# Graph attention over sorted edges followed by a top-2 mixture-of-experts feed-forward

A Trainium2 kernel in raw Bass, and a series of changes to it. Each change is traced through the code, then its result is given.

The kernel sorts the edges by the node that they are summed into, in padded groups of 512 slots, stores key and value rows in DRAM, and then runs one loop over the groups. In that loop the sync queue loads records into a ring of four, GpSimd gathers key/value rows, the tensor engine forms queries, keys and segment sums, and the vector and scalar engines form the scores, keep a running segment maximum and rescale `acc`. After the last group the vector engine divides by the softmax denominator, adds the residual to `xs`, normalizes twice and picks two experts per node. Rows are scattered to expert tiles in DRAM, passed through a two-layer feed-forward with GELU, gathered back and combined. Each engine has its own instruction stream, and explicit semaphores with per-group, per-tile or per-block counts order all of them.

## The inputs

The reference program's inputs, by name, type and shape:

~~~text
x: float32 [3125, 256]
src: int32 [50000]
dst: int32 [50000]
edge_attr_18: float32 [50000, 18]
L0_gnn_Wqkv: float32 [256, 512]
L0_gnn_bqkv: float32 [512]
L0_gnn_Wk_rpe: float32 [18, 128]
L0_gnn_bk_rpe: float32 [128]
L0_gnn_Wq_rpe: float32 [18, 128]
L0_gnn_bq_rpe: float32 [128]
L0_ffn_gamma: float32 [256]
L0_ffn_beta: float32 [256]
L0_ffn_Wr: float32 [256, 8]
L0_ffn_br: float32 [8]
L0_ffn_W1: float32 [8, 256, 512]
L0_ffn_b1: float32 [8, 512]
L0_ffn_W2: float32 [8, 512, 256]
L0_ffn_b2: float32 [8, 256]
~~~

## The kernel

This version passes the check below. Parts that the changes do not touch are left out, as marked.

~~~python
from contextlib import ExitStack
import concourse.bass as bass
from concourse import mybir
P = 128
ALU = mybir.AluOpType
ACT = mybir.ActivationFunctionType
F32 = mybir.dt.float32
BF16 = mybir.dt.bfloat16
I32 = mybir.dt.int32
U32 = mybir.dt.uint32
AX_X = mybir.AxisListType.X
LOW = -1.0e30
LN_EPS = 1e-5
DEN_EPS = 1e-16
def ge(engine, sem, count):
    if isinstance(count, int) and count <= 0:
        return
    engine.wait_ge(sem, count)
def wait_turn(engine, turn, sems, others=(), steps=1):
    count = engine.snap(turn)
    for sem in sems:
        engine.wait_ge(sem, count + (steps - 1) if steps > 1 else count)
    for sem, other in others:
        ge(engine, sem, other)
    engine.reg_add(turn, turn, steps)
def gnn_ffn(nc, x, src, dst, edge_attr, Wqkv, bqkv, Wk_rpe, bk_rpe, Wq_rpe, bq_rpe,
            gamma, beta, Wr, br, W1, b1, W2, b2, out):
    N, DIM = x.shape
    E, NA = edge_attr.shape
    DH = Wk_rpe.shape[1]
    D = 8
    H = DH // D
    DV = DIM // H
    SCALE = float(D) ** -0.5
    PARTS = 3
    KW = PARTS * DH // 2
    KV = KW + DIM
    KD = DIM // P
    NX, _, HID = W1.shape
    MH = HID // P
    NB = -(-N // P)
    TAIL = N - (NB - 1) * P
    SHIFT = 7
    EP = 125
    EC = E // EP
    TB = 8
    NBATCH = EC // TB
    assert EP * EC == E and NBATCH * TB == EC and NBATCH == 2 * NB
    G = 4
    GS = G * P
    GSHIFT = GS.bit_length() - 1
    NG = (E + NB * (GS - 1)) // GS
    RING = 4
    NG = -(-NG // RING) * RING
    NSLOT = NG * GS
    F_T, F_S, F_B, F_EA = 0, 1, 2, 3
    AUG = NA + 1
    STK = 6 * AUG
    RW = F_EA + STK // 2
    LEAD = G
    DVA = DV + 1
    AW = H * DVA
    PADG = 16
    assert (NSLOT // P) % PADG == 0 and STK % 2 == 0 and STK <= P
    TOP = 2
    CB = 5
    NCH = NB // CB
    NC = NB * TOP
    NT = (NC * P + NX * (P - 1)) // P
    TR = 3
    BR = 3 * NX
    HB = HID + DIM
    assert NCH * CB == NB and NT % TR == 0 and NT <= P and NX == 8
    kv_dram = nc.dram_tensor("kv_table", (N, KV), F32, kind="Internal").ap()
    rec_dram = nc.dram_tensor("sorted_edges", (NSLOT + LEAD, RW), F32, kind="Internal").ap()
    routed_dram = nc.dram_tensor("routed_rows", (NT * P, DIM), F32, kind="Internal").ap()
    results_dram = nc.dram_tensor("expert_results", (NT * P, DIM), F32, kind="Internal").ap()
    rec_groups = rec_dram[LEAD:LEAD + NSLOT, :].rearrange("(g p j) r -> g p (j r)", p=P, j=G)
    rec_before = rec_dram[0:NSLOT, :].rearrange("(g p j) r -> g p (j r)", p=P, j=G)
    B_S = (G - 1) * RW + F_S
    rec_fill = rec_dram[0:NSLOT, :].rearrange("(f p j) r -> f p (j r)", p=P, j=PADG)
    with ExitStack() as ctx:
        where = [ctx]
        def sb(name, shape, dt=F32):
            return where[0].enter_context(nc.sbuf_tensor(name, shape, dt))
        def sem(name):
            return ctx.enter_context(nc.semaphore(name))
        bank = [ctx.enter_context(nc.psum_tensor(f"bank{n}", [P, 512], F32)) for n in range(8)]
# ... lines 89 to 152 left out
        where[0] = attn
        rec = [sb(f"rec{n}", [P, G, RW]) for n in range(RING)]
        before = [sb(f"before{n}", [P, 1]) for n in range(RING)]
        kv = [sb(f"kv{n}", [P, G, KV]) for n in range(RING)]
        oh = [sb(f"oh{n}", [P, G, P], BF16) for n in range(2)]
        oh32 = [sb(f"ohw{n}", [P, G, P]) for n in range(RING)]
        new = [sb(f"new{n}", [P, G]) for n in range(2)]
        ohT = [sb(f"ohT{n}", [P, GS], BF16) for n in range(2)]
        eaT = [sb(f"eaT{n}", [STK, GS], BF16) for n in range(2)]
        pen = [sb(f"pen{n}", [H, GS + 1]) for n in range(RING)]
        ke = sb("ke", [P, G, DH])
        prod = sb("prod", [P, G, DH])
        cc = [sb(f"cc{n}", [P, G, H]) for n in range(2)]
# ... lines 166 to 191 left out
        hb = sb("hb", [BR, HB])
        hbres = [sb(f"hbres{n}", [BR, HB]) for n in range(2)]
        hbpart = [sb(f"hbpart{n}", [BR, HB], BF16) for n in range(PARTS)]
        row = sb("row", [BR, 1])
        rowm = sb("rowm", [BR, 4])
        rowexp = sb("rowexp", [BR, 1])
        den = sb("den", [P, CB * H])
        att = sb("att", [P, CB * DIM])
        bst = sb("bst", [P, CB, 6])
        cmv = sb("cmv", [P, CB, 2])
        cstd = sb("cstd", [P, CB])
        crstd = sb("crstd", [P, CB])
        xnT = sb("xnT", [P, KD, CB * P])
# ... lines 205 to 230 left out
        yg = [sb(f"yg{n}", [P, TOP, DIM]) for n in range(CB)]
        ffn.close()
        names = """in_src in_x in_ea in_w in_small consts identb_ready a_ready onehot hist totals tot_sb base_mm chain base_ready blk_ready
            pad_ready pad_done lnchain normed xT_done xT_copied qkv_done table_ready kv_stored moments
            loB_ready loB_used sbc_done loBT_ready cnt_chain cnt_ready lk_done within_ready within_ready pos_chain pos_ready recb_ready
            scat0 scat1
            rec_ready0 rec_ready1 rec_ready2 rec_ready3 kv_ready0 kv_ready1 kv_ready2 kv_ready3 oh_ready new_ready  tr_oh tr_ea tr_s oh32_ready oht_copied eat_copied pen_ready
            wstk recb_const e1_ready e2_ready eres_ready e3_ready lead_done qk_chain qkp1 qkp2 qkp3 qtab_ready
            qk_done ke_ready prod_done c_ready ct_done fw_ready sm_ready  dbuf_ready smt_done diff_ready dT_ready
            f_done fac_ready w_exp w_ready seg_done acc_scaled acc_done init_ready
            ex_w ex_small hb_raw rowc hb_chain hbst_ready prep prep_act norm_ready hnT_done xnT_ready logit_done router router_ready
            route route_pe route_act slot_ready filled zrows_ready sent0 xt_ready0 xt_ready1 xt_ready2 tx_done xt_copied sel_ready
            h_done gelu_done th_done hT_copied y_done y_copied stored0 stored1 stored2
            yg_ready0 yg_ready1 yg_ready2 yg_ready3 yg_ready4 combined out_done""".split()
        S = {}
        for n in names:
            if n not in S:
                S[n] = sem(n)
        ROUTE = 34
        PREP, HALF = 6 * CB + 7, 2 * CB + 5
        block = ctx.enter_context(nc.Block())
        def batches(engine, body):
            body(0, 0)
            body(1, 1)
            with engine.Fori(2, NBATCH - 2, 2) as i:
                body(i, 0)
                body(i + 1, 1)
            body(NBATCH - 2, 0)
            body(NBATCH - 1, 1)
        def groups(engine, body):
            for k in range(RING):
                body(k, k, 0)
            with engine.Fori(1, NG // RING - 1) as i:
                for k in range(RING):
                    body(RING * i + k, k, i)
            for k in range(RING):
                body(NG - RING + k, k, NG // RING - 1)
# ... lines 268 to 275 left out
        def after_sort(engine):
            engine.wait_ge(S["scat0"], 8 * TB * NBATCH)
            engine.wait_ge(S["scat1"], 8 * TB * NBATCH)
            engine.wait_ge(S["kv_stored"], 32 * NB)
            engine.wait_ge(S["wstk"], 2 * PARTS + 5)
            engine.wait_ge(S["qtab_ready"], NB)
            engine.wait_ge(S["pos_ready"], NBATCH)
        @block.sync
        def _(sp):
            sp.dma_start(s_i[:, :], src.rearrange("(p c) -> p c", c=EC)).then_inc(S["in_src"], 16)
            sp.dma_start(t_i[:, :], dst.rearrange("(p c) -> p c", c=EC)).then_inc(S["in_ea"], 16)
            sp.dma_start(xs[:, 0:NB - 1, :], x[0:(NB - 1) * P, :].rearrange("(b p) d -> p b d", p=P)).then_inc(S["in_x"], 16)
            sp.wait_ge(S["init_ready"], 2)
            sp.dma_start(xs[0:TAIL, NB - 1, :], x[(NB - 1) * P:N, :]).then_inc(S["in_x"], 16)
            sp.dma_start(Wqkv_s[:, :, :], Wqkv.rearrange("(k p) n -> p k n", p=P)).then_inc(S["in_w"], 16)
            sp.dma_start(bias[:, :], bqkv.partition_broadcast(P)).then_inc(S["in_w"], 16)
# ... lines 292 to 296 left out
                sp.dma_start(wraw[r + NA:r + AUG, 0:DH], bq_rpe.rearrange("(a n) -> a n", a=1)).then_inc(S["in_small"], 16)
                sp.dma_start(wraw[r + NA:r + AUG, DH:2 * DH], bk_rpe.rearrange("(a n) -> a n", a=1)).then_inc(S["in_small"], 16)
            sp.wait_ge(S["pad_ready"], 4)
            for f in range(NSLOT // P // PADG):
                sp.dma_start(rec_fill[f], padrec[:, :, :].rearrange("p j r -> p (j r)")).then_inc(S["pad_done"], 16)
            sp.dma_start(rec_dram[NSLOT:NSLOT + LEAD, :], padrec[0:LEAD, 0, :]).then_inc(S["pad_done"], 16)
            for k in range(KD):
                sp.dma_start(W1s[:, k, :].rearrange("p (e h) -> p e h", h=HID),
                             W1[:, k * P:(k + 1) * P, :].rearrange("e p h -> p e h")).then_inc(S["ex_w"], 16)
            with sp.Fori(0, NB - 1) as t:
                sp.wait_ge(S["qkp3"], t + 1)
                sp.dma_start(kv_dram[bass.ds(t * P, P), KW:KV], kvrow[:, :]).then_inc(S["kv_stored"], 16)
                sp.dma_start(kv_dram[bass.ds(t * P, P), 0:KW].bitcast(BF16).rearrange("n (a c) -> n a c", c=DH),
                             qkp[:, :, DH:2 * DH]).then_inc(S["kv_stored"], 16)
            sp.wait_ge(S["qkp3"], NB)
            sp.dma_start(kv_dram[(NB - 1) * P:N, KW:KV], kvrow[0:TAIL, :]).then_inc(S["kv_stored"], 16)
            sp.dma_start(kv_dram[(NB - 1) * P:N, 0:KW].bitcast(BF16).rearrange("n (a c) -> n a c", c=DH),
                         qkp[0:TAIL, :, DH:2 * DH]).then_inc(S["kv_stored"], 16)
            after_sort(sp)
            def load_records(g, k, i):
                ge(sp, S["new_ready"], g - RING + 1)
                ge(sp, S["oh_ready"], g - RING + 1)
                ge(sp, S["tr_ea"], g - RING + 1)
                ge(sp, S[f"kv_ready{k}"], i * 16 * G)
                for tile, source, a, b in ((rec[k][:, :, :].rearrange("p j r -> p (j r)"), rec_groups, 0, G * RW),
                                           (before[k][:, :], rec_before, B_S, B_S + 1)):
                    one = source[g][:, a:b] if isinstance(g, int) else source[bass.ds(g, 1)].rearrange("g p r -> (g p) r")[:, a:b]
                    sp.dma_start(tile, one, allow_slow_non_contiguous=True).then_inc(S[f"rec_ready{k}"], 16)
            groups(sp, load_records)
            sp.wait_ge(S["acc_done"], NG)
            for n in range(PARTS):
                sp.dma_start(hb[n * NX:(n + 1) * NX, 0:HID], b1).then_inc(S["hb_raw"], 16)
                sp.dma_start(hb[n * NX:(n + 1) * NX, HID:HB], b2).then_inc(S["hb_raw"], 16)
            sp.dma_start(gamT[:, :], gamma.rearrange("(k p) -> p k", p=P), allow_slow_non_contiguous=True).then_inc(S["ex_small"], 16)
            sp.dma_start(betT[:, :], beta.rearrange("(k p) -> p k", p=P), allow_slow_non_contiguous=True).then_inc(S["ex_small"], 16)
            sp.dma_start(Wr_s[:, :, :], Wr.rearrange("(k p) e -> p k e", p=P)).then_inc(S["ex_small"], 16)
            sp.dma_start(br_s[:, :], br.partition_broadcast(P)).then_inc(S["ex_small"], 16)
            for m in range(MH):
                sp.dma_start(W2s[:, m, :].rearrange("p (e d) -> p e d", d=DIM),
                             W2[:, m * P:(m + 1) * P, :].rearrange("e p d -> p e d")).then_inc(S["ex_w"], 16)
            sp.wait_ge(S["zrows_ready"], 1)
            sp.dma_start(routed_dram.rearrange("(t p) d -> p t d", p=P), zrows[:, None, :].to_broadcast([P, NT, DIM]))\
                .then_inc(S["filled"], 16)
            sp.wait_ge(S["sent0"], 16 * NC)
            sp.wait_ge(S["route"], ROUTE)
            def load_tile(t, k, i):
                ge(sp, S["tx_done"], t - TR + 1)
                sp.dma_start(xt[k][:, :], routed_dram[bass.ds(t * P, P), :]).then_inc(S[f"xt_ready{k}"], 16)
            def store_tile(t, k):
                sp.wait_ge(S["y_copied"], t + 1)
                sp.dma_start(results_dram[bass.ds(t * P, P), :], yt[k][:, :]).then_inc(S[f"stored{k}"], 16)
            def load_store(t, k, i):
                load_tile(t, k, i)
                if not isinstance(t, int) or t >= TR:
                    store_tile(t - TR, k)
# ... lines 352 to 354 left out
            for c in range(NCH):
# ... lines 356 to 358 left out
                sp.dma_start(out[first * P:(first + blocks) * P, :].rearrange("(b p) d -> p b d", p=P),
                             xs[:, first:first + blocks, :]).then_inc(S["out_done"], 16)
            sp.dma_start(out[(NB - 1) * P:N, :], xs[0:TAIL, NB - 1, :]).then_inc(S["out_done"], 16)
            sp.wait_ge(S["out_done"], 16 * (NCH + 1))
        @block.gpsimd
        def _(pool):
# ... lines 365 to 367 left out
            nc.gpsimd.iota(iota[:, :], [[1, P]], base=0, channel_multiplier=0,
                           allow_small_or_imprecise_dtypes=True).then_inc(S["consts"], 1)
            nc.gpsimd.memset(ident[:, :], 0.0).then_inc(S["consts"], 1)
            nc.gpsimd.memset(lower[:, :], 1.0).then_inc(S["consts"], 1)
            nc.gpsimd.memset(upper[:, :], 1.0).then_inc(S["consts"], 1)
            nc.gpsimd.memset(ones[:, :], 1.0).then_inc(S["consts"], 1)
            nc.gpsimd.iota(gid[:, :], [[1, NG]], base=0, channel_multiplier=0,
                           allow_small_or_imprecise_dtypes=True).then_inc(S["consts"], 1)
            pool.wait_ge(S["consts"], 6)
            nc.gpsimd.affine_select(out=ident[:, :], in_=ident[:, :], compare_op=ALU.not_equal, fill=1.0, base=0,
                                    pattern=[[-1, P]], channel_multiplier=1).then_inc(S["consts"], 1)
            nc.gpsimd.affine_select(out=lower[:, :], in_=lower[:, :], compare_op=ALU.is_gt, fill=0.0, base=0,
                                    pattern=[[-1, P]], channel_multiplier=1).then_inc(S["consts"], 1)
            nc.gpsimd.affine_select(out=upper[:, :], in_=upper[:, :], compare_op=ALU.is_gt, fill=0.0, base=0,
                                    pattern=[[1, P]], channel_multiplier=-1).then_inc(S["consts"], 1)
            nc.gpsimd.memset(zrows[:, :], 0.0).then_inc(S["zrows_ready"], 1)
            nc.gpsimd.memset(padrec[:, :, :], 0.0).then_inc(S["pad_ready"], 1)
            pool.wait_ge(S["pad_ready"], 1)
# ... lines 386 to 390 left out
            for n in range(2):
                parts = recb[n][:, :, F_EA:RW].bitcast(BF16).rearrange("p j (b a) -> p j b a", a=AUG)
                nc.gpsimd.memset(parts[:, :, 0:4:3, NA:AUG], 1.0).then_inc(S["recb_const"], 1)
                nc.gpsimd.memset(parts[:, :, 5:6, NA:AUG], 1.0).then_inc(S["recb_const"], 1)
            for n, first in enumerate((3 * AUG, 5 * AUG)):
                nc.gpsimd.affine_select(out=wmask[:, n:n + 1], in_=wmask[:, n:n + 1], compare_op=ALU.is_ge, fill=0.0,
                                        base=-first, pattern=[[0, 1]], channel_multiplier=1).then_inc(S["recb_const"], 1)
            pool.wait_ge(S["pad_done"], 16 * (NSLOT // P // PADG + 1))
            def scatter(i, k):
                if isinstance(i, int):
                    pool.wait_ge(S["pos_ready"], i + 1)
                    pool.wait_ge(S["recb_ready"], i + 1)
                    pool.wait_ge(S["e3_ready"], i + 1)
                else:
                    wait_turn(pool, batch_turn, [S["pos_ready"], S["recb_ready"], S["e3_ready"]])
                for j in range(TB):
                    nc.gpsimd.indirect_dma_start(
# ... lines 408 to 411 left out
            def gather(g, k, i):
                if isinstance(g, int):
                    pool.wait_ge(S[f"rec_ready{k}"], 32 * i + 32)
                    ge(pool, S["qk_done"], g - RING + 1)
                    ge(pool, S["w_ready"], g - RING + 1)
                else:
                    wait_turn(pool, group_turn, [S["qk_done"], S["w_ready"]], [(S[f"rec_ready{k}"], 32 * i + 32)])
                for j in range(G):
                    nc.gpsimd.indirect_dma_start(
                        kv[k][:, j, :], None, kv_dram,
                        bass.IndirectOffsetOnAxis(rec[k][:, j, F_T:F_T + 1].bitcast(I32), 0)).then_inc(S[f"kv_ready{k}"], 16)
            groups(pool, gather)
            pool.wait_ge(S["acc_done"], NG)
            nc.gpsimd.iota(row[:, :], [[0, 1]], base=0, channel_multiplier=1,
                           allow_small_or_imprecise_dtypes=True).then_inc(S["rowc"], 1)
            nc.gpsimd.memset(rowm[:, :], 1.0).then_inc(S["rowc"], 1)
            nc.gpsimd.memset(tzero[:, :], 0.0).then_inc(S["rowc"], 1)
            nc.gpsimd.memset(inner1[:, :, :], 1.0).then_inc(S["rowc"], 1)
            pool.wait_ge(S["rowc"], 4)
            nc.gpsimd.memset(inner1[:, :, 0:1], 0.0).then_inc(S["rowc"], 1)
            for n in range(2):
                nc.gpsimd.affine_select(out=rowm[:, n:n + 1], in_=rowm[:, n:n + 1], compare_op=ALU.is_ge, fill=0.0,
                                        base=-(n + 1) * NX, pattern=[[0, 1]], channel_multiplier=1).then_inc(S["rowc"], 1)
            pool.wait_ge(S["filled"], 16)
            pool.wait_ge(S["slot_ready"], 1)
            for c in range(NC):
                nc.gpsimd.indirect_dma_start(routed_dram, bass.IndirectOffsetOnAxis(slot[:, c:c + 1], 0),
                                             hn[:, c // TOP, :], None).then_inc(S["sent0"], 16)
            for k in range(TR):
                pool.wait_ge(S[f"stored{k}"], 16 * (NT // TR))
            for b in range(NB):
                ge(pool, S["combined"], TOP * (b - CB + 1))
# ... lines 444 to 448 left out
        def _(dve):
            V = nc.vector
            prep_turn, router_turn = dve.alloc_register("prep_turn"), dve.alloc_register("router_turn")
            dve.reg_mov(prep_turn, PREP + 1)
            dve.reg_mov(router_turn, 1)
            V.memset(acc[:, :], 0.0).then_inc(S["init_ready"], 1)
            V.memset(xs[:, NB - 1, :], 0.0).then_inc(S["init_ready"], 1)
            V.memset(zrow[:, :], 0.0).then_inc(S["init_ready"], 1)
            dve.wait_ge(S["in_src"], 16)
# ... lines 458 to 466 left out
            dve.wait_ge(S["consts"], 9)
            V.tensor_copy(identb[:, :], ident[:, :]).then_inc(S["identb_ready"], 1)
            V.tensor_copy(iotab[:, :], iota[:, :]).then_inc(S["identb_ready"], 1)
            a_cols = loBT[0][0:EP, 4:8, 0:100]
# ... lines 471 to 474 left out
            for a in range(4):
                w = EC // 4
                V.tensor_tensor(hiA[:, a * w:(a + 1) * w, :], iota[0:EP, None, 0:NB].to_broadcast([EP, w, NB]),
                                loBT[0][0:EP, 4 + a, 0:100, None].to_broadcast([EP, w, NB]), ALU.is_equal).then_inc(S["a_ready"], 1)
            def onehot(i, k):
                first = i * TB
                cols = b_f[:, first:first + TB] if isinstance(i, int) else b_f[:, bass.ds(first, TB)]
                return V.tensor_tensor(loB[k][:, :, :], iota[0:EP, None, :].to_broadcast([EP, TB, P]),
                                       cols.unsqueeze(2).to_broadcast([EP, TB, P]), ALU.is_equal)
            def pass1(i, k):
                ge(dve, S["hist"], i - 1)
                onehot(i, k).then_inc(S["onehot"], 1)
# ... lines 487 to 520 left out
            def normalize(t):
                ge(dve, S["xT_done"], t)
                V.tensor_scalar(xl[:, :], xs[:, bass.ds(t, 1), :].rearrange("p a d -> p (a d)"),
                                negmean[:, bass.ds(t, 1)], rstd[:, bass.ds(t, 1)],
                                ALU.add, ALU.mult).then_inc(S["normed"], 1)
            def projected(t):
                dve.wait_ge(S["qkv_done"], t + 1)
                ge(dve, S["kv_stored"], 32 * t)
                V.tensor_tensor(kvrow[:, :], bank[7][:, 2 * DH:2 * DH + DIM], bias[:, 2 * DH:2 * DH + DIM], ALU.add)
                V.tensor_tensor(qk32[:, :], bank[7][:, 0:2 * DH], bias[:, 0:2 * DH], ALU.add).then_inc(S["table_ready"], 1)
            def second_rest(t):
                dve.wait_ge(S["qkp1"], t + 1)
                V.tensor_tensor(qkres[:, :], qk32[:, :], qkp[:, 0, :], ALU.subtract).then_inc(S["qk_chain"], 1)
            def third_rest(t):
                dve.wait_ge(S["qkp2"], t + 1)
                V.tensor_tensor(qkp[:, 2, :], qkres[:, :], qkp[:, 1, :], ALU.subtract).then_inc(S["qkp3"], 1)
            def lo_onehot(i, k):
                ge(dve, S["loB_used"], i - 1)
                onehot(i, k).then_inc(S["loB_ready"], 1)
# ... lines 540 to 546 left out
            def after_first_part(i, k):
                raw = ea_raw[:, bass.ds(i * (TB * NA), TB * NA)].rearrange("p (j a) -> p j a", a=NA)
                parts = recb[k][:, :, F_EA:RW].bitcast(BF16).rearrange("p j (b a) -> p j b a", a=AUG)
                dve.wait_ge(S["e1_ready"], i + 1)
                V.tensor_tensor(eres[k][:, :, :], raw, parts[:, :, 0, 0:NA], ALU.subtract).then_inc(S["eres_ready"], 1)
            def third_part(i, k):
                parts = recb[k][:, :, F_EA:RW].bitcast(BF16).rearrange("p j (b a) -> p j b a", a=AUG)
                dve.wait_ge(S["e2_ready"], i + 1)
                V.tensor_tensor(parts[:, :, 2, 0:NA], eres[k][:, :, :], parts[:, :, 1, 0:NA], ALU.subtract)\
                    .then_inc(S["e3_ready"], 1)
# ... lines 557 to 621 left out
            def starts(g, k, i):
                dve.wait_ge(S[f"rec_ready{k}"], 32 * i + 32)
                ge(dve, S["tr_s"], g - 1)
                V.tensor_tensor(new[k % 2][:, 1:G], rec[k][:, 1:G, F_S], rec[k][:, 0:G - 1, F_S], ALU.not_equal)
                V.tensor_tensor(new[k % 2][:, 0:1], rec[k][:, 0, F_S:F_S + 1], before[k][:, :], ALU.not_equal).then_inc(S["new_ready"], 1)
            def onehots(g, k, tiles_of):
                ge(dve, S["tr_oh"], g - 1)
                ge(dve, S["oh32_ready"], g - 1)
                for j in tiles_of:
                    ins = V.tensor_scalar(oh[k % 2][:, j, :], iotab[:, :], rec[k][:, j, F_B:F_B + 1], None, ALU.is_equal)
                if j == G - 1:
                    ins.then_inc(S["oh_ready"], 1)
            def products(g, k):
                dve.wait_ge(S["ke_ready"], g + 1)
                for a in range(2):
                    V.tensor_tensor(prod[:, 2 * a:2 * a + 2, :],
                                    bank[3 + a][:, :].rearrange("p (j c) -> p j c", c=2 * DH)[:, :, 0:DH],
                                    ke[:, 2 * a:2 * a + 2, :], ALU.mult).then_inc(S["prod_done"], 1)
            def scores(g, k):
                dve.wait_ge(S["prod_done"], 2 * g + 2)
                V.tensor_reduce(cc[k % 2][:, :, :].rearrange("p j h -> p (j h)"),
                                prod[:, :, :].rearrange("p j (h d) -> p (j h) d", d=D), AX_X, ALU.add).then_inc(S["c_ready"], 1)
            def maxima(g, k, i):
                dve.wait_ge(S["pen_ready"], g + 1)
                dve.wait_ge(S["ct_done"], g + 1)
                first = isinstance(g, int) and g == 0
                ahead = not isinstance(g, int) or g + 3 < NG
                before_it = fw[(k - 1) % 2][:, GS - 1:GS]
                V.tensor_tensor_scan(fw[k % 2][:, :], pen[k][:, 0:GS], bank[5][0:H, :],
                                     LOW if first else before_it, ALU.add, ALU.max).then_inc(S["fw_ready"], 1)
                if ahead:
                    starts(g + 3, (k + 3) % RING, i + (k + 3) // RING)
                V.tensor_scalar(goes_on[:, :], pen[k][:, 0:1], 0.0, None, ALU.is_equal)
                dve.wait_ge(S["fw_ready"], g + 1)
                ge(dve, S["smt_done"], g)
                V.tensor_tensor_scan(segm[:, GS - 1::-1], pen[k][:, GS:0:-1], fw[k % 2][:, GS - 1::-1],
                                     LOW, ALU.add, ALU.max).then_inc(S["sm_ready"], 1)
                if ahead:
                    onehots(g + 3, (k + 3) % RING, range(G // 2))
                if not first:
                    dve.wait_ge(S["sm_ready"], g + 1)
                    V.scalar_tensor_tensor(dbuf[:, 0:1], segm[:, 0:1], before_it, goes_on[:, :], ALU.subtract, ALU.mult)\
                        .then_inc(S["dbuf_ready"], 1)
                if ahead:
                    onehots(g + 3, (k + 3) % RING, range(G // 2, G))
            def shifts(g, k):
                dve.wait_ge(S["smt_done"], g + 1)
                V.tensor_tensor(diff[k][:, :, :].rearrange("p j h -> p (j h)"), cc[k % 2][:, :, :].rearrange("p j h -> p (j h)"),
                                bank[6][:, 0:G * H], ALU.subtract).then_inc(S["diff_ready"], 1)
                V.tensor_copy(dT[k][:, :], bank[6][:, G * H:G * H + H]).then_inc(S["dT_ready"], 1)
            def weighted(g, k):
                dve.wait_ge(S["w_exp"], g + 1)
                V.tensor_tensor(wv[k % 2][:, :, :, 0:DV],
                                kv[k][:, :, KW:KV].rearrange("p j (h d) -> p j h d", d=DV),
                                wv[k % 2][:, :, :, DV:DVA].to_broadcast([P, G, H, DV]), ALU.mult).then_inc(S["w_ready"], 1)
            def shrink(g, k):
                here = dve.value_load(blk_i[0:1, bass.ds(g, 1)], min_val=0, max_val=NB - 1)
# ... lines 679 to 681 left out
                V.tensor_tensor(mine.rearrange("p (h d) -> p h d", d=DVA), mine.rearrange("p (h d) -> p h d", d=DVA),
                                fac[k][:, :, None].to_broadcast([P, H, DVA]), ALU.mult).then_inc(S["acc_scaled"], 1)
                return mine
            def accumulate(g, mine):
                dve.wait_ge(S["acc_scaled"], g + 1)
                dve.wait_ge(S["seg_done"], g + 1)
                V.tensor_tensor(mine, mine, bank[7][:, 0:AW], ALU.add).then_inc(S["acc_done"], 1)
            for n in range(RING - 1):
                starts(n, n, 0)
# ... lines 691 to 708 left out
            dve.wait_ge(S["acc_done"], NG)
            dve.wait_ge(S["ex_small"], 16 * 4)
            def stepper(sem, turn, c, each):
                n = [0, 0]
                def did(ins):
                    n[0] += 1
                    ins.then_inc(sem, 1)
                def settle():
                    if isinstance(c, int):
                        dve.wait_ge(sem, c * each + n[0])
                    else:
                        wait_turn(dve, turn, [sem], steps=n[0] - n[1])
                    n[1] = n[0]
                return did, settle, n
            def norms(c):
                did, settle, n = stepper(S["prep"], prep_turn, c, PREP)
                heads = acc[:, bass.ds(c * (CB * AW), CB * AW)].rearrange("p (q d) -> p q d", d=DVA)
                xc = xs[:, bass.ds(c * CB, CB), :].rearrange("p q d -> p (q d)")
                def block_of(table, q):
                    return table[:, bass.ds(c * CB + q, 1), :].rearrange("p a d -> p (a d)")
                def moments(table):
                    for q in range(CB):
                        did(V.bn_stats(bst[:, q, :], block_of(table, q)))
                    settle()
                    for q in range(CB):
                        did(V.bn_aggr(cmv[:, q, :], bst[:, q, :]))
                    settle()
                    did(V.tensor_scalar(cstd[:, :], cmv[:, :, 1], LN_EPS, None, ALU.add))
                did(V.tensor_scalar(den[:, :], heads[:, :, DV], DEN_EPS, None, ALU.add))
                settle()
                did(V.reciprocal(den[:, :], den[:, :]))
                settle()
                did(V.tensor_tensor(att[:, :].rearrange("p (q d) -> p q d", d=DV), heads[:, :, 0:DV],
                                    den[:, :, None].to_broadcast([P, CB * H, DV]), ALU.mult))
                settle()
                did(V.tensor_tensor(xc, xc, att[:, :], ALU.add))
                settle()
                moments(xs)
                assert n[0] == HALF
                dve.wait_ge(S["prep_act"], 2 * c + 1)
                did(V.reciprocal(crstd[:, :], cstd[:, :]))
                settle()
                for q in range(CB):
                    did(V.tensor_scalar(block_of(hn, q), block_of(xs, q), cmv[:, q, 0:1], crstd[:, q:q + 1], ALU.subtract, ALU.mult))
                settle()
                moments(hn)
                dve.wait_ge(S["prep_act"], 2 * c + 2)
                did(V.reciprocal(crstd[:, :], cstd[:, :]))
                settle()
                for q in range(CB):
                    ins = V.tensor_scalar(block_of(hn, q), block_of(hn, q), cmv[:, q, 0:1], crstd[:, q:q + 1], ALU.subtract, ALU.mult)
                    did(ins) if q + 1 < CB else ins.then_inc(S["norm_ready"], 1)
                dve.wait_ge(S["norm_ready"], c + 1)
                settle()
                assert n[0] == PREP, n[0]
            def router(c):
                did, settle, n = stepper(S["router"], router_turn, c, 2 * CB + 3)
                dve.wait_ge(S["logit_done"], c + 1)
                did(V.tensor_tensor(lg[:, :, :], bank[5][:, 0:CB * NX].rearrange("p (q e) -> p q e", e=NX),
                                    br_s[:, None, :].to_broadcast([P, CB, NX]), ALU.add))
# ... lines 769 to 772 left out
                for q in range(CB):
                    did(V.max_index(topi[:, q, :], top[:, q, :], lg[:, q, :]))
                settle()
                did(V.tensor_copy(tops[:, bass.ds(c * CB, CB), :], top[:, :, 0:TOP]))
                did(V.tensor_copy(topf[:, bass.ds(c * (CB * TOP), CB * TOP)].rearrange("p (q n) -> p q n", n=TOP), topi[:, :, 0:TOP]))
                settle()
            norms(0)
            with dve.Fori(1, NCH) as c:
                norms(c)
                router(c - 1)
            router(NCH - 1)
            at = [0]
            def route(ins):
                at[0] += 1
                ins.then_inc(S["route"], 1)
                dve.wait_ge(S["route"], at[0])
            dve.wait_ge(S["rowc"], 7)
            route(V.tensor_tensor(hit[:, :, :], topf[:, None, :].to_broadcast([P, NX, NC]),
                                  iota[:, 0:NX, None].to_broadcast([P, NX, NC]), ALU.is_equal))
# ... lines 792 to 818 left out
            tiles_known = at[0]
            dve.wait_ge(S["hb_raw"], 16 * 2 * PARTS)
            left = hb
            for n in range(PARTS):
# ... lines 823 to 836 left out
            def choose(t, k):
                ge(dve, S["y_done"], t - TR + 1)
                V.tensor_copy(selw[k][:, :], sel[:, bass.ds(t, 1)].to_broadcast([BR, P])).then_inc(S["sel_ready"], 1)
            def copy_hidden(t, k):
                dve.wait_ge(S["th_done"], t + 1)
                ge(dve, S["y_done"], t - TR + 1)
                V.tensor_copy(hidT[k][:, :], bank[4][:, :]).then_inc(S["hT_copied"], 1)
            def copy_results(t, k, i):
                dve.wait_ge(S["y_done"], t + 1)
                ge(dve, S[f"stored{k}"], 16 * i)
                V.tensor_copy(yt[k][:, :], bank[5 + k][:, 0:DIM]).then_inc(S["y_copied"], 1)
            choose(0, 0)
            choose(1, 1)
            def results(t, k, i):
                copy_hidden(t, k)
                if not isinstance(t, int) or t + 2 < NT:
                    choose(t + 2, (k + 2) % TR)
                copy_results(t, k, i)
# ... lines 855 to 864 left out
        def _(act):
            A = nc.scalar
# ... lines 867 to 879 left out
            def copy_xT(t):
                act.wait_ge(S["xT_done"], t + 1)
                ge(act, S["qkv_done"], t)
                A.activation(xlT[:, :], bank[3][:, 0:DIM], ACT.Copy).then_inc(S["xT_copied"], 1)
            def first_part(t):
                act.wait_ge(S["table_ready"], t + 1)
                ge(act, S["kv_stored"], 32 * t)
                ge(act, S["qtab_ready"], t)
                A.activation(qkp[:, 0, :], qk32[:, :], ACT.Copy).then_inc(S["qkp1"], 1)
            def second_part(t):
                act.wait_ge(S["qk_chain"], t + 1)
                A.activation(qkp[:, 1, :], qkres[:, :], ACT.Copy).then_inc(S["qkp2"], 1)
            def keep_queries(t):
                act.wait_ge(S["qkp3"], t + 1)
                A.activation(q_tab[:, bass.ds(t, 1), :, :].rearrange("p t a c -> p (t a) c"), qkp[:, :, 0:DH], ACT.Copy)\
                    .then_inc(S["qtab_ready"], 1)
# ... lines 896 to 911 left out
            def turned_places(i, k):
                act.wait_ge(S["loB_used"], i + 1)
                ge(act, S["lk_done"], i - 1)
                A.activation(loBT[k][:, :, 0:EP], bank[2][:, :].bitcast(BF16).rearrange("p (j e) -> p j e", e=P)[:, :, 0:EP],
                             ACT.Copy).then_inc(S["loBT_ready"], 1)
# ... lines 917 to 953 left out
            def exps(g, k):
                act.wait_ge(S["diff_ready"], g + 1)
                ge(act, S["seg_done"], g - 1)
                A.activation(wv[k % 2][:, :, :, DV], diff[k][:, :, :], ACT.Exp).then_inc(S["w_exp"], 1)
            def factor(g, k):
                act.wait_ge(S["f_done"], g + 1)
                A.activation(fac[k][:, :], bank[6][:, 0:H], ACT.Exp, scale=-1.0).then_inc(S["fac_ready"], 1)
# ... lines 961 to 976 left out
            def roots(c):
                for n in range(2):
                    act.wait_ge(S["prep"], c * PREP + (HALF if n == 0 else PREP - CB))
                    A.activation(cstd[:, :], cstd[:, :], ACT.Sqrt).then_inc(S["prep_act"], 1)
# ... lines 981 to 1002 left out
            def gelu(t, k):
                act.wait_ge(S["h_done"], t + 1)
                ge(act, S["th_done"], t - TR + 1)
                A.activation(hid[k][:, :], bank[1 + k][:, :], ACT.Gelu).then_inc(S["gelu_done"], 1)
# ... lines 1007 to 1009 left out
            def activate(t, k, i):
                inner = not isinstance(t, int)
                if inner or t + 1 < NT:
                    gelu(t + 1, (k + 1) % TR)
                if inner or t + 2 < NT:
                    copy_tile(t + 2, (k + 2) % TR)
            tiles(act, activate)
        @block.tensor
        def _(pe):
            T = nc.tensor
# ... lines 1020 to 1037 left out
            def turn_x(t):
                pe.wait_ge(S["normed"], t + 1)
                ge(pe, S["xT_copied"], t)
                for a in range(KD):
                    mm = T.transpose(bank[3][:, a * P:(a + 1) * P], xl[:, a * P:(a + 1) * P], ident[:, :])
                mm.then_inc(S["xT_done"], 1)
# ... lines 1044 to 1101 left out
            def turn_edges(g, k, i):
                pe.wait_ge(S["oh_ready"], g + 1)
                ge(pe, S["oht_copied"], g)
                for j in range(G):
                    mm = T.transpose(bank[0][:, :].bitcast(BF16)[:, j * P:(j + 1) * P], oh[k % 2][:, j, :], identb[:, :])
                mm.then_inc(S["tr_oh"], 1)
                pe.wait_ge(S[f"rec_ready{k}"], 32 * i + 32)
                ge(pe, S["eat_copied"], g)
                for j in range(G):
                    mm = T.transpose(bank[1][0:STK, :].bitcast(BF16)[:, j * P:(j + 1) * P], rec[k][:, j, F_EA:RW].bitcast(BF16),
                                     identb[:, :])
                mm.then_inc(S["tr_ea"], 1)
                pe.wait_ge(S["new_ready"], g + 1)
                ge(pe, S["pen_ready"], g)
                for j in range(G):
                    mm = T.matmul(bank[2][0:H, j::G], new[k % 2][:, j:j + 1].to_broadcast([P, H]), ident[:, :],
                                  start=True, stop=True, skip_group_check=True)
                mm.then_inc(S["tr_s"], 1)
            def queries_keys(g, k, i):
                here = pe.value_load(blk_i[0:1, bass.ds(g, 1)], min_val=0, max_val=NB - 1)
                pe.wait_ge(S["oht_copied"], g + 1)
                pe.wait_ge(S["eat_copied"], g + 1)
                pe.wait_ge(S[f"kv_ready{k}"], (16 * G) * i + 16 * G)
                ge(pe, S["prod_done"], 2 * g)
                for j in range(G):
                    o = bank[3 + j // 2][:, (j % 2) * 2 * DH:(j % 2 + 1) * 2 * DH]
                    T.matmul(o, eaT[k % 2][:, j * P:(j + 1) * P], Wrpe[:, :], start=True, stop=False, skip_group_check=True)
                    for a in range(PARTS):
                        T.matmul(o[:, 0:DH], ohT[k % 2][:, j * P:(j + 1) * P],
                                 q_tab[:, bass.ds(here, 1), a, :].rearrange("p b c -> p (b c)"), start=False, stop=False,
                                 skip_group_check=True)
                    for a in range(PARTS):
                        mm = T.matmul(o[:, DH:2 * DH], identb[:, :], kv[k][:, j, 0:KW].bitcast(BF16)[:, a * DH:(a + 1) * DH],
                                      start=False, stop=(a == PARTS - 1), skip_group_check=True)
                mm.then_inc(S["qk_done"], 1)
            def turn_scores(g, k):
                pe.wait_ge(S["c_ready"], g + 1)
                ge(pe, S["fw_ready"], g)
                for j in range(G):
                    mm = T.transpose(bank[5][0:H, j::G], cc[k % 2][:, j, :], ident[:, :])
                mm.then_inc(S["ct_done"], 1)
            def turn_maxima(g, k):
                if isinstance(g, int):
                    pe.wait_ge(S["sm_ready"], g + 1)
                    ge(pe, S["dbuf_ready"], g)
                    ge(pe, S["fac_ready"], g)
                else:
                    wait_turn(pe, maxima_turn, [S["sm_ready"]], [(S["dbuf_ready"], g), (S["fac_ready"], g)])
                for j in range(G):
                    T.transpose(bank[6][:, j * H:(j + 1) * H], segm[:, j::G], ident[0:H, 0:H])
                T.transpose(bank[6][:, G * H:(G + 1) * H], dbuf[:, :], ident[0:H, 0:H]).then_inc(S["smt_done"], 1)
            def growth(g, k):
                pe.wait_ge(S["dT_ready"], g + 1)
                pe.wait_ge(S["oh32_ready"], g + 1)
                T.matmul(bank[6][:, 0:H], oh32[k][:, 0, :], dT[k][:, :], start=True, stop=True,
                         skip_group_check=True).then_inc(S["f_done"], 1)
# ... lines 1158 to 1211 left out
            def turn_tile(t, k, i):
                pe.wait_ge(S[f"xt_ready{k}"], 16 * i + 16)
                ge(pe, S["xt_copied"], t)
                for a in range(KD):
                    mm = T.transpose(bank[0][:, a * P:(a + 1) * P], xt[k][:, a * P:(a + 1) * P], ident[:, :])
                mm.then_inc(S["tx_done"], 1)
            def expert_of(t):
                return pe.value_load(texp_i[0:1, bass.ds(t, 1)], min_val=0, max_val=NX - 1)
# ... lines 1220 to 1229 left out
            def turn_hidden(t, k):
                pe.wait_ge(S["gelu_done"], t + 1)
                ge(pe, S["hT_copied"], t)
                for m in range(MH):
                    mm = T.transpose(bank[4][:, m * P:(m + 1) * P], hid[k][:, m * P:(m + 1) * P], ident[:, :])
                mm.then_inc(S["th_done"], 1)
# ... lines 1236 to 1256 left out
INPUTS = ['x', 'src', 'dst', 'edge_attr_18', 'L0_gnn_Wqkv', 'L0_gnn_bqkv', 'L0_gnn_Wk_rpe', 'L0_gnn_bk_rpe',
          'L0_gnn_Wq_rpe', 'L0_gnn_bq_rpe', 'L0_ffn_gamma', 'L0_ffn_beta', 'L0_ffn_Wr', 'L0_ffn_br', 'L0_ffn_W1',
          'L0_ffn_b1', 'L0_ffn_W2', 'L0_ffn_b2']
def kernel(**inputs):
# ... lines 1261 to 1266 left out
    for name in INPUTS:
        a = _np.ascontiguousarray(inputs[name])
        arrays[f"in_{name}"] = a
        args.append(nc.dram_tensor(f"in_{name}", a.shape, _mybir.dt.from_np(a.dtype), kind="ExternalInput").ap())
    shape = tuple(inputs['x'].shape)
    args.append(nc.dram_tensor("out_x", shape, _mybir.dt.from_np(_np.dtype("float32")), kind="ExternalOutput").ap())
# ... lines 1273 to 1276 left out
~~~

## The check

Each version is built for the chip and then run in the instruction-level simulator with its race detector on. The run must end, and the outputs must be finite and agree with the reference within bounds. A version can fail by a data race (a PSUM bank conflict among them), a semaphore race, a deadlock, NaN or inf, wrong values, a read of memory that it has not written, or a refusal by the build. The simulator fills memory that was never written with NaN and refuses most reads of bytes that still belong to an earlier tile.

## Change 1, to the kernel above

~~~diff
--- before.py
+++ after.py
@@ -300,9 +300,6 @@
             for f in range(NSLOT // P // PADG):
                 sp.dma_start(rec_fill[f], padrec[:, :, :].rearrange("p j r -> p (j r)")).then_inc(S["pad_done"], 16)
             sp.dma_start(rec_dram[NSLOT:NSLOT + LEAD, :], padrec[0:LEAD, 0, :]).then_inc(S["pad_done"], 16)
-            for k in range(KD):
-                sp.dma_start(W1s[:, k, :].rearrange("p (e h) -> p e h", h=HID),
-                             W1[:, k * P:(k + 1) * P, :].rearrange("e p h -> p e h")).then_inc(S["ex_w"], 16)
             with sp.Fori(0, NB - 1) as t:
                 sp.wait_ge(S["qkp3"], t + 1)
                 sp.dma_start(kv_dram[bass.ds(t * P, P), KW:KV], kvrow[:, :]).then_inc(S["kv_stored"], 16)
@@ -313,6 +310,12 @@
             sp.dma_start(kv_dram[(NB - 1) * P:N, 0:KW].bitcast(BF16).rearrange("n (a c) -> n a c", c=DH),
                          qkp[0:TAIL, :, DH:2 * DH]).then_inc(S["kv_stored"], 16)
             after_sort(sp)
+            def load_ahead():
+                sp.dma_start(W1s[:, 0, :].rearrange("p (e h) -> p e h", h=HID), W1[:, 0:P, :].rearrange("e p h -> p e h")).then_inc(S["ex_w"], 16)
+                sp.dma_start(W1s[:, 1, :].rearrange("p (e h) -> p e h", h=HID), W1[:, P:2 * P, :].rearrange("e p h -> p e h")).then_inc(S["ex_w"], 16)
+                sp.wait_ge(S["zrows_ready"], 1)
+                sp.dma_start(routed_dram.rearrange("(t p) d -> p t d", p=P), zrows[:, None, :].to_broadcast([P, NT, DIM]))\
+                    .then_inc(S["filled"], 16)
             def load_records(g, k, i):
                 ge(sp, S["new_ready"], g - RING + 1)
                 ge(sp, S["oh_ready"], g - RING + 1)
@@ -322,6 +325,8 @@
                                            (before[k][:, :], rec_before, B_S, B_S + 1)):
                     one = source[g][:, a:b] if isinstance(g, int) else source[bass.ds(g, 1)].rearrange("g p r -> (g p) r")[:, a:b]
                     sp.dma_start(tile, one, allow_slow_non_contiguous=True).then_inc(S[f"rec_ready{k}"], 16)
+                if isinstance(g, int) and g == RING - 1:
+                    load_ahead()
             groups(sp, load_records)
             sp.wait_ge(S["acc_done"], NG)
             for n in range(PARTS):
@@ -334,9 +339,6 @@
             for m in range(MH):
                 sp.dma_start(W2s[:, m, :].rearrange("p (e d) -> p e d", d=DIM),
                              W2[:, m * P:(m + 1) * P, :].rearrange("e p d -> p e d")).then_inc(S["ex_w"], 16)
-            sp.wait_ge(S["zrows_ready"], 1)
-            sp.dma_start(routed_dram.rearrange("(t p) d -> p t d", p=P), zrows[:, None, :].to_broadcast([P, NT, DIM]))\
-                .then_inc(S["filled"], 16)
             sp.wait_ge(S["sent0"], 16 * NC)
             sp.wait_ge(S["route"], ROUTE)
             def load_tile(t, k, i):
~~~

The two `W1s` loads and the zero fill of `routed_dram` move on the sync queue into `load_ahead`, issued once after the first `RING` calls of `load_records`. Two things are to be checked: whether `W1s` and `zrows` share no bytes with tiles in use while the group loop runs, and whether every wait on `ex_w` and `filled` still covers the transfers its reader needs.

The kernel above issues the `W1s` transfers before its `kv_dram` stores, so those weights stay in SBUF through the whole group loop. `zrows` is set by a GpSimd memset ahead of the edge scatters and read after `sp.wait_ge(S["acc_done"], NG)`. Both buffers therefore already hold live data across every group and share no bytes with its tiles. The moved transfers fall inside that span. The wait on `zrows_ready` needs only that memset, which depends on nothing the sync queue does in the loop.

`load_ahead` runs when `g` is the integer 3. The slice `0:100` against `w = EC // 4` gives EC = 400, E = 50000 and NG = 124, so the loop's tail passes 120 to 123 and the call happens once. `projected` reads `2 * DH + DIM` columns of a 512-column bank with DH = 128, so KD is at most 2 and two loads fill `W1s`.

The increments of `ex_w` keep their order and their total of 16 * (KD + MH), a sum reached only when every load has landed; the waits on it stand in lines left out and are unchanged. `filled` gets its 16 from the single fill, and `pool.wait_ge(S["filled"], 16)` holds the row scatters until then.

Verdict: it passes the check.

Result: the version passed the check.

## Change 2, to the kernel above

~~~diff
--- before.py
+++ after.py
@@ -156,7 +156,7 @@
         kv = [sb(f"kv{n}", [P, G, KV]) for n in range(RING)]
         oh = [sb(f"oh{n}", [P, G, P], BF16) for n in range(2)]
         oh32 = [sb(f"ohw{n}", [P, G, P]) for n in range(RING)]
-        new = [sb(f"new{n}", [P, G]) for n in range(2)]
+        new = [sb(f"new{n}", [P, G], BF16) for n in range(2)]
         ohT = [sb(f"ohT{n}", [P, GS], BF16) for n in range(2)]
         eaT = [sb(f"eaT{n}", [STK, GS], BF16) for n in range(2)]
         pen = [sb(f"pen{n}", [H, GS + 1]) for n in range(RING)]
@@ -195,7 +195,7 @@
         row = sb("row", [BR, 1])
         rowm = sb("rowm", [BR, 4])
         rowexp = sb("rowexp", [BR, 1])
-        den = sb("den", [P, CB * H])
+        den = sb("den", [P, NB * H])
         att = sb("att", [P, CB * DIM])
         bst = sb("bst", [P, CB, 6])
         cmv = sb("cmv", [P, CB, 2])
@@ -238,7 +238,7 @@
             wstk recb_const e1_ready e2_ready eres_ready e3_ready lead_done qk_chain qkp1 qkp2 qkp3 qtab_ready
             qk_done ke_ready prod_done c_ready ct_done fw_ready sm_ready  dbuf_ready smt_done diff_ready dT_ready
             f_done fac_ready w_exp w_ready seg_done acc_scaled acc_done init_ready
-            ex_w ex_small hb_raw rowc hb_chain hbst_ready prep prep_act norm_ready hnT_done xnT_ready logit_done router router_ready
+            ex_w ex_small hb_raw rowc hb_chain hbst_ready residual den prep prep_act norm_ready hnT_done xnT_ready logit_done router router_ready
             route route_pe route_act slot_ready filled zrows_ready sent0 xt_ready0 xt_ready1 xt_ready2 tx_done xt_copied sel_ready
             h_done gelu_done th_done hT_copied y_done y_copied stored0 stored1 stored2
             yg_ready0 yg_ready1 yg_ready2 yg_ready3 yg_ready4 combined out_done""".split()
@@ -247,7 +247,7 @@
             if n not in S:
                 S[n] = sem(n)
         ROUTE = 34
-        PREP, HALF = 6 * CB + 7, 2 * CB + 5
+        PREP, HALF = 6 * CB + 3, 2 * CB + 1
         block = ctx.enter_context(nc.Block())
         def batches(engine, body):
             body(0, 0)
@@ -432,6 +432,16 @@
             for n in range(2):
                 nc.gpsimd.affine_select(out=rowm[:, n:n + 1], in_=rowm[:, n:n + 1], compare_op=ALU.is_ge, fill=0.0,
                                         base=-(n + 1) * NX, pattern=[[0, 1]], channel_multiplier=1).then_inc(S["rowc"], 1)
+            pool.wait_ge(S["den"], 2)
+            with pool.Fori(0, NCH) as c:
+                heads = acc[:, bass.ds(c * (CB * AW), CB * AW)].rearrange("p (q d) -> p q d", d=DVA)
+                xc = xs[:, bass.ds(c * CB, CB), :].rearrange("p q d -> p (q d)")
+                nc.gpsimd.tensor_tensor(att[:, :].rearrange("p (q d) -> p q d", d=DV), heads[:, :, 0:DV],
+                                        den[:, bass.ds(c * (CB * H), CB * H)].unsqueeze(2).to_broadcast([P, CB * H, DV]), ALU.mult)\
+                    .then_inc(S["residual"], 1)
+                pool.wait_ge(S["residual"], 2 * c + 1)
+                nc.gpsimd.tensor_tensor(xc, xc, att[:, :], ALU.add).then_inc(S["residual"], 1)
+                pool.wait_ge(S["residual"], 2 * c + 2)
             pool.wait_ge(S["filled"], 16)
             pool.wait_ge(S["slot_ready"], 1)
             for c in range(NC):
@@ -657,13 +667,13 @@
                 V.tensor_tensor_scan(segm[:, GS - 1::-1], pen[k][:, GS:0:-1], fw[k % 2][:, GS - 1::-1],
                                      LOW, ALU.add, ALU.max).then_inc(S["sm_ready"], 1)
                 if ahead:
-                    onehots(g + 3, (k + 3) % RING, range(G // 2))
+                    onehots(g + 3, (k + 3) % RING, range(1))
                 if not first:
                     dve.wait_ge(S["sm_ready"], g + 1)
                     V.scalar_tensor_tensor(dbuf[:, 0:1], segm[:, 0:1], before_it, goes_on[:, :], ALU.subtract, ALU.mult)\
                         .then_inc(S["dbuf_ready"], 1)
                 if ahead:
-                    onehots(g + 3, (k + 3) % RING, range(G // 2, G))
+                    onehots(g + 3, (k + 3) % RING, range(1, G))
             def shifts(g, k):
                 dve.wait_ge(S["smt_done"], g + 1)
                 V.tensor_tensor(diff[k][:, :, :].rearrange("p j h -> p (j h)"), cc[k % 2][:, :, :].rearrange("p j h -> p (j h)"),
@@ -722,8 +732,6 @@
                 return did, settle, n
             def norms(c):
                 did, settle, n = stepper(S["prep"], prep_turn, c, PREP)
-                heads = acc[:, bass.ds(c * (CB * AW), CB * AW)].rearrange("p (q d) -> p q d", d=DVA)
-                xc = xs[:, bass.ds(c * CB, CB), :].rearrange("p q d -> p (q d)")
                 def block_of(table, q):
                     return table[:, bass.ds(c * CB + q, 1), :].rearrange("p a d -> p (a d)")
                 def moments(table):
@@ -734,15 +742,7 @@
                         did(V.bn_aggr(cmv[:, q, :], bst[:, q, :]))
                     settle()
                     did(V.tensor_scalar(cstd[:, :], cmv[:, :, 1], LN_EPS, None, ALU.add))
-                did(V.tensor_scalar(den[:, :], heads[:, :, DV], DEN_EPS, None, ALU.add))
-                settle()
-                did(V.reciprocal(den[:, :], den[:, :]))
-                settle()
-                did(V.tensor_tensor(att[:, :].rearrange("p (q d) -> p q d", d=DV), heads[:, :, 0:DV],
-                                    den[:, :, None].to_broadcast([P, CB * H, DV]), ALU.mult))
-                settle()
-                did(V.tensor_tensor(xc, xc, att[:, :], ALU.add))
-                settle()
+                dve.wait_ge(S["residual"], 2 * c + 2)
                 moments(xs)
                 assert n[0] == HALF
                 dve.wait_ge(S["prep_act"], 2 * c + 1)
@@ -776,6 +776,9 @@
                 did(V.tensor_copy(tops[:, bass.ds(c * CB, CB), :], top[:, :, 0:TOP]))
                 did(V.tensor_copy(topf[:, bass.ds(c * (CB * TOP), CB * TOP)].rearrange("p (q n) -> p q n", n=TOP), topi[:, :, 0:TOP]))
                 settle()
+            V.tensor_scalar(den[:, :], acc[:, :].rearrange("p (q d) -> p q d", d=DVA)[:, :, DV], DEN_EPS, None, ALU.add).then_inc(S["den"], 1)
+            dve.wait_ge(S["den"], 1)
+            V.reciprocal(den[:, :], den[:, :]).then_inc(S["den"], 1)
             norms(0)
             with dve.Fori(1, NCH) as c:
                 norms(c)
@@ -1114,7 +1117,7 @@
                 pe.wait_ge(S["new_ready"], g + 1)
                 ge(pe, S["pen_ready"], g)
                 for j in range(G):
-                    mm = T.matmul(bank[2][0:H, j::G], new[k % 2][:, j:j + 1].to_broadcast([P, H]), ident[:, :],
+                    mm = T.matmul(bank[2][0:H, j::G], new[k % 2][:, j:j + 1].to_broadcast([P, H]), identb[:, :],
                                   start=True, stop=True, skip_group_check=True)
                 mm.then_inc(S["tr_s"], 1)
             def queries_keys(g, k, i):
~~~

The softmax division and residual add move from `norms` to a GpSimd loop, with `den` computed once for all blocks; `new` becomes BF16 and the `onehots` split shifts. Two things are to be checked: whether the semaphores `den` and `residual` order every cross-engine access to `den`, `att` and `xs`, and whether `PREP` and `HALF` match the `prep` increments that `roots` and `stepper` count.

Two vector instructions fill `den` after the wait for `acc_done` at NG, the second behind `dve.wait_ge(S["den"], 1)`. GpSimd's multiply stands behind `pool.wait_ge(S["den"], 2)`, so it reads final `acc` and `den`. GpSimd alone touches `att`: the add waits for `residual` at 2c + 1, and the trip ends by waiting for 2c + 2. `norms` waits for 2c + 2 before `moments(xs)` reads its slice, while later trips write other slices. The GpSimd loop waits on nothing from `norms`, so no circle arises.

With CB = 5, `moments(xs)` makes 11 increments of `prep`, which is HALF. One reciprocal, five scalings and `moments(hn)` bring 28, which is PREP - CB, the second wait in `roots`. A reciprocal and four scalings end at 33, which is PREP. `prep_turn` starts at 34, the first count of the next block.

In `turn_edges` the BF16 `new` now meets `identb`, the identity that also turns the BF16 `oh`, and flags 0 and 1 are exact. The `onehots` ranges cover slices 0 and 1 to 3, with one `oh_ready` at slice 3.

Verdict: it passes the check.

Result: the version passed the check.

## Change 3, on top of change 2

~~~diff
--- before.py
+++ after.py
@@ -673,7 +673,7 @@
                     V.scalar_tensor_tensor(dbuf[:, 0:1], segm[:, 0:1], before_it, goes_on[:, :], ALU.subtract, ALU.mult)\
                         .then_inc(S["dbuf_ready"], 1)
                 if ahead:
-                    onehots(g + 3, (k + 3) % RING, range(1, G))
+                    onehots(g + 3, (k + 3) % RING, range(G // 2, G))
             def shifts(g, k):
                 dve.wait_ge(S["smt_done"], g + 1)
                 V.tensor_tensor(diff[k][:, :, :].rearrange("p j h -> p (j h)"), cc[k % 2][:, :, :].rearrange("p j h -> p (j h)"),
~~~

In `maxima`, the second `onehots` call for group `g + 3` now covers `range(G // 2, G)`, while the first keeps `range(1)`. Two things are to be checked: whether the two calls together write every slice `oh[k % 2][:, j, :]` that the group's readers use, and whether `oh_ready` rises exactly once per group, after the last of those writes.

G is 4. For group `g + 3` the first call, `onehots(g + 3, (k + 3) % RING, range(1))`, writes slice 0 of `oh[k % 2]`. The second now runs over `range(G // 2, G)`, slices 2 and 3. Slice 1 is written by neither. `turn_edges` nevertheless transposes `oh[k % 2][:, j, :]` for every `j` in `range(G)`, and `queries_keys` multiplies `ohT[k % 2][:, j * P:(j + 1) * P]` with `q_tab` for every `j`.

`oh_ready` rises where `j == G - 1`. The first call ends at 0 and adds nothing; the second ends at 3 and adds one. The count is still one per group, after the last write that is made, so every wait passes and nothing stalls or races.

`maxima` prepares groups from 3 on, so slice 1 of both buffers keeps the finite one-hots of the groups prepared before the loop, in lines left out. In every later group the 128 edge slots with `j` = 1 select query rows by another group's `F_B` values. A quarter of the scores is then formed with the wrong queries, and the attention output comes out wrong.

Verdict: it gives wrong values.

Result: the version gave wrong values.

~~~text
output 0 (3125, 256): relative error 5.039e-01 (under 2e-2 is asked for); farthest at (2969, 155): 1.0550227165222168 for -4.766083240509033
~~~
